# A change to a kernel

A Trainium2 kernel in raw Bass. Each change is traced through the code before it is run; then its result is given, and at the end why.

## The inputs

From the reference program:

~~~python
kernel_name = 'mk_hybrid_d1_jaxref_r8_4f498b'
~~~

The reference program's inputs, by name, type and shape:

~~~text
L0_attn_a_residual: float32 [2, 1024, 128]
L0_attn_a_w_fc: float32 [128, 128]
L0_attn_a_w_proj: float32 [128, 128]
L0_attn_a_ln_g: float32 [128]
L0_attn_a_ln_b: float32 [128]
L0_attn_b_Wq: float32 [128, 128]
L0_attn_b_bq: float32 [128]
L0_attn_b_Wk: float32 [128, 128]
L0_attn_b_bk: float32 [128]
L0_attn_b_Wv: float32 [128, 128]
L0_attn_b_bv: float32 [128]
L0_attn_b_Wbeta: float32 [128, 16]
L0_attn_b_bbeta: float32 [16]
L0_attn_b_Wo: float32 [128, 128]
L0_attn_b_bo: float32 [128]
L0_ffn_W1: float32 [8, 128, 512]
L0_ffn_b1: float32 [8, 512]
L0_ffn_W2: float32 [8, 512, 128]
L0_ffn_b2: float32 [8, 128]
~~~

## The kernel

This version passes the check below.

~~~python
from contextlib import ExitStack
import concourse.bass as bass
from concourse import mybir
ALU = mybir.AluOpType
ACT = mybir.ActivationFunctionType
F32 = mybir.dt.float32
AX_X = mybir.AxisListType.X
P = 128
C = 128
NB = 2
BLK = 8
QT_ = 4
NT = 2
NQ = NT * BLK // QT_
GB = P // NB
NE = 8
FF = 512
FC = FF // P
AH = 4
AD = C // AH
NM = 4
H = 16
D = C // H
RV = 10
R = 2 * D
PW = 3 * C + H
SEG = 16
EPS = 1e-5
TINY = 1e-18
ROUND = 2.0 ** 23
ROUND_S = 1.5 * 2.0 ** 23
Y_STAGES = ("bias2", "bias2ed", "project", "out", "outed")
def spread(own, other):
    s, other, n_other, filling = [], list(other), len(other), False
    for n, stage in enumerate(own):
        s.append(stage)
        filling = stage[0] in ("down", "mix") or filling and stage[0] not in ("weigh", "mixed")
        while n_other - len(other) < n_other * (n + 1) // len(own):
            if filling and other[0][0] in Y_STAGES:
                break
            s.append(other.pop(0))
            while other and (s[-1][0] in ("bias2", "out")
                             or s[-1][0] == "turn" and s[-1][1] in "PQ"):
                s.append(other.pop(0))
    return s + other
def attend(q):
    s = []
    for h in range(AH):
        s += [("score", q, h, m) for m in range(NM)]
        if h:
            s += [("mix", q, h - 1, i) for i in range(QT_)]
    return s + [("mix", q, AH - 1, i) for i in range(QT_)] + [("mixed", q)]
def norm(what, q):
    return [("stats", what, q), ("norm", what, q)]
def turn_x(what, q):
    return [("turn", "x", what, q)]
def route(f):
    return [("route", f), ("turn", "w", f), ("bias2", f), ("bias2ed", f)]
def experts(units, more):
    s, before = [], []
    for unit in units:
        own = [("up", *unit, n) for n in range(2 * FC)] + before
        before = [("down", *unit, n) for n in range(2 * QT_)] + [("weigh", *unit)]
        s += spread(own, more.get(unit, []))
    return s + before
def passes(*fs):
    return [(f, e) for f in fs for e in range(NE)]
def project(q):
    return [("project", q, i) for i in range(QT_)] + [("lengths", q)]
def blocks(t, half):
    s = [("block", t, j, part) for j in range(half * QT_, (half + 1) * QT_) for part in range(4)]
    return s + [("block", t, BLK, 3)] * half
def transfers(t):
    return ([("turn", "P", t, n) for n in range(2)] + [("unfold", t, n) for n in range(2)]
            + [("turn", "Q", t, n) for n in range(2)] + [("add", t)])
def chain(t):
    return [("state", t, g) for g in range(GB if t == 0 else GB - 1)]
def turn_states(t):
    return [("turn", "S", t, n) for n in range(2)] + [("carry", 0)] * (t == 0)
def read(t, half):
    return [("read", t, j) for j in range(half * QT_, (half + 1) * QT_)]
def put_out(t, half):
    return [("turn", "O", t, half), ("out", t, half), ("outed", t, half)]
def mingle(*lists):
    at = [((n + 0.5) / len(l), k, n) for k, l in enumerate(lists) for n in range(len(l))]
    return [lists[k][n] for _, k, n in sorted(at)]
def plan():
    def taken(stages, n):
        out = stages[:n]
        del stages[:n]
        return out
    def recur_in(q, a, c):
        return (norm("D", q) + taken(a, 4) + turn_x("D", q) + project(q) + mingle(taken(a, 8), taken(c, 6))
                + [("roots", q)] + mingle(taken(a, 6), taken(c, 6)) + [("keys", q)])
    s = norm("Y", 0) + norm("Z", 0) + turn_x("Z", 0) + attend(0) + norm("F", 0) + turn_x("F", 0)
    s += experts(passes(0), {(0, 0): route(0), (0, 3): norm("Y", 1), (0, 4): norm("Z", 1), (0, 5): turn_x("Z", 1)})
    m = blocks(0, 0)
    a = attend(1)
    s += recur_in(0, a, [])
    s += mingle(taken(a, 12), taken(m, 6)) + a + norm("F", 1) + turn_x("F", 1)
    more = {(1, u): taken(m, 2) for u in range(NE)}
    more[1, 0] += route(1)
    more[1, 5] += norm("Y", 2)
    more[1, 6] += norm("Z", 2)
    more[1, 7] += turn_x("Z", 2)
    s += experts(passes(1), more)
    m += blocks(0, 1)
    a = attend(2)
    s += recur_in(1, a, [])
    s += mingle(taken(a, 12), taken(m, 6)) + a + norm("F", 2) + turn_x("F", 2)
    more = {(2, u): taken(m, 2) for u in range(6)}
    more[2, 0] += route(2)
    c = chain(0)
    more[2, 5] += transfers(0) + norm("Y", 3)
    more[2, 6] = mingle(norm("Z", 3), taken(c, 9))
    more[2, 7] = turn_x("Z", 3) + taken(c, 9)
    s += experts(passes(2), more)
    m += blocks(1, 0)
    a = attend(3)
    s += recur_in(2, a, c)
    s += mingle(taken(a, 12), taken(m, 7)) + a + norm("F", 3) + turn_x("F", 3)
    more = {(3, u): mingle(taken(m, 3), taken(c, 12)) for u in range(3)}
    more[3, 0] += route(3)
    more[3, 3] = turn_states(0) + read(0, 0)[:2]
    more[3, 4] = read(0, 0)[2:] + put_out(0, 0)
    more[3, 5] = norm("F", 4) + read(0, 1)[:2] + put_out(0, 1)[:0]
    more[3, 6] = turn_x("F", 4) + read(0, 1)[2:] + [("route", 4)]
    more[3, 7] = route(4)[1:] + put_out(0, 1)
    s += experts(passes(3), more)
    m += blocks(1, 1)
    c = chain(1)
    more = {(4, 0): norm("D", 3), (4, 1): turn_x("D", 3) + project(3) + [("roots", 3), ("keys", 3)]}
    for u in range(2, NE):
        more[4, u] = taken(m, 3)
    more[4, 7] += transfers(1) + norm("F", 5) + turn_x("F", 5)
    more[5, 0] = mingle(route(5), taken(c, 12))
    for u in range(1, 4):
        more[5, u] = taken(c, 17)
    more[5, 4] = turn_states(1) + read(1, 0)[:2]
    more[5, 5] = read(1, 0)[2:] + put_out(1, 0)
    more[5, 6] = norm("F", 6) + read(1, 1)[:2]
    more[5, 7] = turn_x("F", 6) + [("route", 6)] + read(1, 1)[2:]
    more[6, 0] = route(6)[1:]
    more[6, 1] = put_out(1, 1)
    more[6, 5] = norm("F", 7)
    more[6, 6] = turn_x("F", 7)
    more[6, 7] = route(7)
    s += experts(passes(4, 5, 6, 7), more)
    return s
def layer_kernel(nc, residual, w_fc, w_proj, ln_g, ln_b, Wq, bq, Wk, bk, Wv, bv, Wbeta, bbeta, Wo, bo,
                 W1, b1, W2, b2, out):
    stages = plan()
    def order(*kinds):
        return {s: n for n, s in enumerate(x for x in stages if x[0] in kinds)}
    norm_no = order("norm")
    turn_no = order("turn")
    turns = 2 + len(turn_no)
    y_no = {}
    for s in stages:
        if s[0] == "mix" and s[2] == s[3] == 0:
            y_no["mix", s[1]] = len(y_no)
        elif s[0] in ("bias2", "project", "out"):
            y_no[s] = len(y_no)
        elif s[0] == "down" and s[3] == 0:
            y_no["down", s[1], s[2]] = len(y_no)
    z_no = {s: n for n, s in enumerate(s for s in stages if s[0] == "score" or s[0] == "up" and s[3] % 2 == 0)}
    state_no, unfold_no, read_no = order("state"), order("unfold"), order("read")
    out_no = order("out")
    with ExitStack() as ctx:
        def sb(name, shape):
            return ctx.enter_context(nc.sbuf_tensor(name, [P, *shape], F32))
        def bank(name):
            return ctx.enter_context(nc.psum_tensor(name, [P, 512], F32))
        def sem(name):
            return ctx.enter_context(nc.semaphore(name))
        X = sb("X", [NB * BLK, C])
        w1 = sb("w1", [NE, FF])
        w2 = sb("w2", [NE, FC, C])
        b1_cols = sb("b1_cols", [NE * FC])
        b2_rows = sb("b2_rows", [C])
        table_k = sb("table_k", [NM, AH, P])
        table_v = sb("table_v", [NM, AD])
        gain = sb("gain", [1])
        shift = sb("shift", [1])
        w_in = sb("w_in", [PW])
        b_in = sb("b_in", [PW])
        w_out = sb("w_out", [C])
        b_out = sb("b_out", [C])
        ones = sb("ones", [P])
        ident = sb("ident", [P])
        numbers = sb("numbers", [NE])
        halves = sb("halves", [QT_])
        stat = sb("stat", [2, QT_, 6])
        mv = sb("mv", [2, QT_, 2])
        var_eps = sb("var_eps", [2, QT_])
        rstd = sb("rstd", [2, QT_])
        YN = sb("YN", [4, QT_, C])
        zT = sb("zT", [2, QT_ * P])
        dT = sb("dT", [2, QT_ * P])
        xT = sb("xT", [2, QT_ * P])
        rt = sb("rt", [8, QT_])
        hit = sb("hit", [QT_, NE])
        wt = sb("wt", [4, QT_, NE])
        wT = sb("wT", [2, QT_ * P])
        hid = sb("hid", [2, 4, 512])
        qkvb = sb("qkvb", [BLK, PW])
        nkb = sb("nkb", [BLK, C])
        beta = sb("beta", [QT_, H])
        kn = sb("kn", [3, QT_, H])
        M = sb("M", [R, H, D])
        tmp = sb("tmp", [R, H, D])
        by_q = sb("by_q", [R, H, D])
        dl = sb("dl", [R, H])
        res = sb("res", [NB, BLK, R, H])
        pT = sb("pT", [D, P])
        qT = sb("qT", [D, P])
        first = sb("first", [NB, D])
        unfolded = sb("unfolded", [2, H, D, NB, SEG])
        ST = sb("ST", [D, P])
        S = sb("S", [D, H, D])
        O = sb("O", [BLK, H, D])
        early = M[:, :, :, :].rearrange("p r h e -> p (r h e)")
        wfc, wproj, b1_rows = (early[:, i * C:(i + 1) * C] for i in range(3))
        wfc4 = early[:, 3 * C:(3 + NM) * C].rearrange("p (m h d) -> p m h d", m=NM, h=AH)
        oT = pT
        TB = [bank(f"TB{i}") for i in range(2)]
        ZB = [bank(f"ZB{i}") for i in range(2)]
        YB = [bank(f"YB{i}") for i in range(2)]
        CB = ctx.enter_context(nc.psum_tensor("CB", [P, NB, GB, D], F32))
        x_in = [sem(f"x_in{q}") for q in range(NQ)]
        consts_in = sem("consts_in")
        w_in_in = sem("w_in_in")
        ff_in = sem("ff_in")
        pool_consts = sem("pool_consts")
        ident_ready = sem("ident_ready")
        var_ready = sem("var_ready")
        eps_added = sem("eps_added")
        rstd_ready = sem("rstd_ready")
        norm_ready = sem("norm_ready")
        wfc4_ready = sem("wfc4_ready")
        turn_full = sem("turn_full")
        turn_used = sem("turn_used")
        z_full = sem("z_full")
        z_used = sem("z_used")
        squared = sem("squared")
        y_full = sem("y_full")
        y_used = sem("y_used")
        route_ready = sem("route_ready")
        keys_ready = sem("keys_ready")
        length2_ready = sem("length2_ready")
        roots_ready = sem("roots_ready")
        m_ready = sem("m_ready")
        m_ready_pool = sem("m_ready_pool")
        dl_ready = sem("dl_ready")
        outer_ready = sem("outer_ready")
        by_q_ready = sem("by_q_ready")
        res_ready = sem("res_ready")
        unfold_zeroed = sem("unfold_zeroed")
        unfold_in = [sem(f"unfold_in{i}") for i in range(2)]
        state_full = sem("state_full")
        state_ready = sem("state_ready")
        o_ready = sem("o_ready")
        stored = sem("stored")
        dve_done = sem("dve_done")
        N_SMALL = 7
        def quad(t, q):
            return t[:, q * QT_:(q + 1) * QT_, :]
        def flat(ap):
            return ap.rearrange("p a b -> p (a b)")
        def x_dram(a, q, b):
            t, half = divmod(q, 2)
            return a[b].rearrange("(t g j) c -> t g j c", t=NT, j=BLK)[t, :, half * QT_:(half + 1) * QT_, :]
        def x_rows(q, b):
            return X[b * GB:(b + 1) * GB, q * QT_:(q + 1) * QT_, :]
        def turned(s):
            return 2 + turn_no[s] + 1
        def updates(t, j):
            return t * (BLK - 1) + j
        block = ctx.enter_context(nc.Block())
        @block.sync
        def _(sp):
            for b in range(NB):
                sp.dma_start(x_rows(0, b), x_dram(residual, 0, b)).then_inc(x_in[0], 16)
            sp.dma_start(wfc, w_fc).then_inc(consts_in, 16)
            sp.dma_start(wproj, w_proj).then_inc(consts_in, 16)
            sp.dma_start(gain[:, :], ln_g.rearrange("(c o) -> c o", o=1)).then_inc(consts_in, 16)
            sp.dma_start(shift[:, :], ln_b.rearrange("(c o) -> c o", o=1)).then_inc(consts_in, 16)
            sp.dma_start(b1_rows[0:NE * FC, :], b1.rearrange("e (c p) -> (e c) p", p=P)).then_inc(consts_in, 16)
            sp.dma_start(b2_rows[0:NE, :], b2).then_inc(consts_in, 16)
            sp.dma_start(b_out[0:1, :], bo.rearrange("(o c) -> o c", o=1)).then_inc(consts_in, 16)
            for q in range(1, NQ):
                for b in range(NB):
                    sp.dma_start(x_rows(q, b), x_dram(residual, q, b)).then_inc(x_in[q], 16)
            for e in range(NE):
                sp.dma_start(w1[:, e, :], W1[e]).then_inc(ff_in, 16)
                sp.dma_start(w2[:, e, :, :], W2[e].rearrange("(c p) d -> p c d", p=P)).then_inc(ff_in, 16)
            at = 0
            for w, bias in ((Wq, bq), (Wk, bk), (Wv, bv), (Wbeta, bbeta)):
                n = w.shape[1]
                sp.dma_start(w_in[:, at:at + n], w).then_inc(w_in_in, 16)
                sp.dma_start(b_in[:, at:at + n],
                             bias.rearrange("(o c) -> o c", o=1).broadcast_to([P, n])).then_inc(w_in_in, 16)
                at += n
            sp.dma_start(w_out[:, :], Wo).then_inc(w_in_in, 16)
            def unfold(t, seg):
                n = t * (GB // SEG) + seg
                if n >= 2:
                    was, part = divmod(n - 2, GB // SEG)
                    last = min((part + 1) * SEG, GB if was == 0 else GB - 1) - 1
                    sp.wait_ge(state_full, state_no["state", was, last] + 1)
                sp.wait_ge(turn_used, turned(("turn", "P", t, 1)))
                for h in range(H):
                    sp.dma_start(unfolded[h * D:(h + 1) * D, n % 2, h, :, :, :],
                                 pT[h:P:H, :, :].rearrange("x e (b g) -> x e b g", b=NB)
                                 [:, :, :, seg * SEG:(seg + 1) * SEG]).then_inc(unfold_in[n % 2], 16)
            sp.wait_ge(unfold_zeroed, 1)
            for s in stages:
                if s[0] == "unfold":
                    unfold(s[1], s[2])
                elif s[0] == "state" and s[2] in (SEG, 2 * SEG):
                    unfold(s[1], s[2] // SEG + 1)
            for q in range(NQ):
                sp.wait_ge(y_used, y_no["down", NQ + q, NE - 1] + 1)
                for b in range(NB):
                    sp.dma_start(x_dram(out, q, b), x_rows(q, b)).then_inc(stored, 16)
            sp.wait_ge(stored, 16 * NQ * NB)
        @block.gpsimd
        def _(pool):
            pool.memset(ident[:, :], 1.0).then_inc(pool_consts, 1)
            pool.wait_ge(pool_consts, 1)
            pool.affine_select(out=ident[:, :], in_=ident[:, :], compare_op=ALU.is_equal, fill=0.0, base=0,
                               pattern=[[-1, P]], channel_multiplier=1).then_inc(ident_ready, 1)
            pool.memset(halves[:, :], -0.5).then_inc(pool_consts, 1)
            pool.wait_ge(pool_consts, 2)
            pool.memset(table_k[:, :, :, :], 0.0)
            pool.memset(ones[:, :], 1.0)
            pool.iota(numbers[:, :], pattern=[[1, NE]], base=0, channel_multiplier=0,
                      allow_small_or_imprecise_dtypes=True)
            pool.memset(ST[:, :, 0:P:GB], 0.0).then_inc(pool_consts, 1)
            unfold_set = False
            for s in stages:
                if s[0] == "stats":
                    n = norm_no["norm", s[1], s[2]]
                    pool.wait_ge(var_ready, n + 1)
                    pool.tensor_scalar(var_eps[:, n % 2, :], mv[:, n % 2, :, 1], EPS, 1.0, ALU.add,
                                       ALU.mult).then_inc(eps_added, 1)
                    pool.wait_ge(eps_added, n + 1)
                    pool.tensor_tensor(rstd[:, n % 2, :], var_eps[:, n % 2, :], halves[:, 0:QT_],
                                       ALU.pow).then_inc(rstd_ready, 1)
                elif s[0] == "block" and s[2] < BLK and s[3] >= 2:
                    b, j, part = s[1:]
                    n = b * BLK + j
                    if part == 2 and j:
                        pool.wait_ge(dl_ready, updates(b, j))
                        pool.tensor_tensor(tmp[:, RV:R, :, :],
                                           dl[:, RV:R, :].rearrange("p r (h o) -> p r h o", o=1)
                                           .to_broadcast([P, R - RV, H, D]),
                                           nkb[:, j, :].rearrange("p (o h e) -> p o h e", o=1, h=H)
                                           .to_broadcast([P, R - RV, H, D]), ALU.mult).then_inc(outer_ready, 1)
                    elif part == 3:
                        if j:
                            pool.wait_ge(by_q_ready, n)
                            pool.wait_ge(outer_ready, updates(b, j))
                            pool.tensor_tensor(M[:, RV:R, :, :], M[:, RV:R, :, :], tmp[:, RV:R, :, :],
                                               ALU.add).then_inc(m_ready_pool, 1)
                            pool.wait_ge(m_ready_pool, updates(b, j))
                        pool.wait_ge(m_ready, n + 1)
                        if n:
                            pool.wait_ge(res_ready, n)
                        pool.tensor_tensor(by_q[:, :, :, :].rearrange("p r h e -> p r (h e)"),
                                           M[:, :, :, :].rearrange("p r h e -> p r (h e)"),
                                           qkvb[:, j, 0:C].rearrange("p (o c) -> p o c", o=1)
                                           .to_broadcast([P, R, C]), ALU.mult).then_inc(by_q_ready, 1)
                if not unfold_set and s[0] == "up":
                    unfold_set = True
                    pool.memset(unfolded[:, :, :, :, :, :], 0.0).then_inc(unfold_zeroed, 1)
        @block.tensor
        def _(pe):
            fills = [0]
            def turn(parts, n):
                bank_ = TB[n % 2]
                if n >= 2:
                    pe.wait_ge(turn_used, n - 1)
                for at, ap, rows, cols in parts:
                    last = pe.transpose(bank_[0:rows, at:at + cols], ap, ident[0:cols, 0:cols])
                last.then_inc(turn_full, 1)
            def y_bank(key):
                n = y_no[key]
                if n >= 2:
                    pe.wait_ge(y_used, n - 1)
                return YB[n % 2]
            pe.wait_ge(ident_ready, 1)
            pe.wait_ge(consts_in, 16 * N_SMALL)
            pe.wait_ge(wfc4_ready, 1)
            turn([(m * P, flat(wfc4[:, m, :, :]), P, P) for m in range(NM)], 0)
            turn([(0, wproj, P, P), (P, b1_rows[0:NE * FC, :], P, NE * FC)], 1)
            pe.wait_ge(pool_consts, 3)
            unfolds = 0
            for s in stages:
                kind = s[0]
                if kind == "turn":
                    n = 2 + turn_no[s]
                    what = s[1]
                    if what == "x":
                        k = norm_no["norm", s[2], s[3]]
                        pe.wait_ge(norm_ready, k + 1)
                        turn([(i * P, YN[:, k % 4, i, :], P, P) for i in range(QT_)], n)
                    elif what == "w":
                        pe.wait_ge(route_ready, s[2] + 1)
                        turn([(i * P, wt[:, s[2] % 4, i, :], NE, P) for i in range(QT_)], n)
                    elif what == "P":
                        pe.wait_ge(m_ready, BLK * (s[2] + 1))
                        pe.wait_ge(m_ready_pool, updates(s[2], BLK - 1))
                        turn([(i * P, flat(M[:, D:R, :, 4 * s[3] + i]), P, P) for i in range(4)], n)
                    elif what == "Q":
                        pe.wait_ge(m_ready, BLK * (s[2] + 1))
                        pe.wait_ge(m_ready_pool, updates(s[2], BLK - 1))
                        turn([(i * P, flat(M[:, 4 * s[3] + i, :, :]), P, P) for i in range(4)], n)
                    elif what == "S":
                        pe.wait_ge(state_ready, GB if s[2] == 0 else 2 * GB)
                        turn([(i * P, ST[:, 4 * s[3] + i, :], P, P) for i in range(4)], n)
                    elif what == "O":
                        pe.wait_ge(o_ready, read_no["read", s[2], 4 * s[3] + 3] + 1)
                        turn([(i * P, O[:, 4 * s[3] + i, :, :].rearrange("p h d -> p (h d)"), P, P)
                              for i in range(4)], n)
                elif kind == "score":
                    q, h, m = s[1:]
                    if h == m == 0:
                        pe.wait_ge(turn_used, turned(("turn", "x", "Z", q)))
                    z = z_no[s]
                    if z >= 2:
                        pe.wait_ge(z_used, z - 1)
                    pe.matmul(ZB[z % 2][:, :], table_k[:, m, h, :], zT[:, q % 2, :], start=True,
                              stop=True).then_inc(z_full, 1)
                elif kind == "mix":
                    q, h, i = s[1:]
                    k = q * AH + h
                    if h == i == 0:
                        y_bank(("mix", q))
                    yb = YB[y_no["mix", q] % 2]
                    if i == 0:
                        pe.wait_ge(squared, NM * (k + 1))
                    for m in range(NM):
                        last = pe.matmul(yb[:, i * C + h * AD:i * C + (h + 1) * AD],
                                         hid[:, k % 2, m, i * P:(i + 1) * P], table_v[:, m, :],
                                         start=(m == 0), stop=(m == NM - 1))
                    if h == AH - 1 and i == QT_ - 1:
                        last.then_inc(y_full, 1)
                elif kind == "bias2":
                    f = s[1]
                    pe.wait_ge(turn_used, turned(("turn", "w", f)))
                    yb = y_bank(s)
                    for i in range(QT_):
                        last = pe.matmul(yb[:, i * C:(i + 1) * C], wT[0:NE, f % 2, i * P:(i + 1) * P],
                                         b2_rows[0:NE, :], start=True, stop=True)
                    last.then_inc(y_full, 1)
                elif kind == "up":
                    f, e, n = s[1:]
                    c, half = divmod(n, 2)
                    if e == 0 and n == 0:
                        pe.wait_ge(ff_in, 16 * 2 * NE)
                        pe.wait_ge(turn_used, turned(("turn", "x", "F", f)))
                    z = z_no["up", f, e, 2 * c]
                    if z >= 2 and not half:
                        pe.wait_ge(z_used, z - 1)
                    cols = slice(half * 2 * P, (half + 1) * 2 * P)
                    last = pe.matmul(ZB[z % 2][:, cols], w1[:, e, c * P:(c + 1) * P], xT[:, f % 2, cols],
                                     start=True, stop=True)
                    if half:
                        last.then_inc(z_full, 1)
                elif kind == "down":
                    f, e, n = s[1:]
                    i, half = divmod(n, 2)
                    u = f * NE + e
                    if n == 0:
                        y_bank(("down", f, e))
                        pe.wait_ge(z_used, z_no["up", f, e, 2 * FC - 2] + 1)
                    yb = YB[y_no["down", f, e] % 2]
                    for c in range(half * FC // 2, (half + 1) * FC // 2):
                        last = pe.matmul(yb[:, i * C:(i + 1) * C], hid[:, u % 2, c, i * P:(i + 1) * P],
                                         w2[:, e, c, :], start=(c == 0), stop=(c == FC - 1))
                    if n == 2 * QT_ - 1:
                        last.then_inc(y_full, 1)
                elif kind == "project":
                    q, i = s[1:]
                    if i == 0:
                        pe.wait_ge(w_in_in, 16 * 9)
                        pe.wait_ge(turn_used, turned(("turn", "x", "D", q)))
                    pe.matmul(y_bank(s)[:, 0:PW], dT[:, q % 2, i * P:(i + 1) * P], w_in[:, :], start=True,
                              stop=True).then_inc(y_full, 1)
                elif kind == "add":
                    t = s[1]
                    pe.wait_ge(turn_used, turned(("turn", "Q", t, 1)))
                    if t:
                        pe.wait_ge(state_ready, GB)
                    for b in range(NB):
                        pe.matmul(CB[:, b, :, :], ident[:, :],
                                  qT[:, :, b * GB:(b + 1) * GB].rearrange("p d g -> p g d"),
                                  start=True, stop=True)
                elif kind == "state":
                    t, g = s[1:]
                    n = t * (GB // SEG) + g // SEG
                    if g % SEG == 0:
                        pe.wait_ge(unfold_in[n % 2], 16 * H * (n // 2 + 1))
                    if t or g:
                        pe.wait_ge(state_ready, t * (GB + 1) + g)
                    for b in range(NB):
                        last = pe.matmul(CB[:, b, g, :],
                                         unfolded[:, n % 2, :, :, b, g % SEG].rearrange("p h e -> p (h e)"),
                                         ST[:, :, b * GB + g], start=False, stop=True, skip_group_check=True)
                    last.then_inc(state_full, 1)
                elif kind == "out":
                    b, n = s[1:]
                    pe.wait_ge(turn_used, turned(("turn", "O", b, n)))
                    yb = y_bank(s)
                    for i in range(QT_):
                        pe.matmul(yb[:, i * C:(i + 1) * C], ones[0:1, :], b_out[0:1, :], start=True, stop=False)
                        last = pe.matmul(yb[:, i * C:(i + 1) * C], oT[:, n * QT_ + i, :], w_out[:, :],
                                         start=False, stop=True)
                    last.then_inc(y_full, 1)
        @block.scalar
        def _(act):
            act.wait_ge(pool_consts, 3)
            act.wait_ge(turn_full, 1)
            for h in range(AH):
                rows = slice(h * AD, (h + 1) * AD)
                last = act.activation(table_k[rows, :, h, :], TB[0][rows, :].rearrange("p (m c) -> p m c", m=NM),
                                      ACT.Copy)
            last.then_inc(turn_used, 1)
            act.wait_ge(turn_full, 2)
            act.activation(table_v[:, :, :], TB[1][:, 0:C].rearrange("p (m d) -> p m d", m=NM), ACT.Copy)
            act.activation(b1_cols[:, :], TB[1][:, P:P + NE * FC], ACT.Copy).then_inc(turn_used, 1)
            for s in stages:
                kind = s[0]
                if kind == "turn":
                    n = 2 + turn_no[s]
                    act.wait_ge(turn_full, n + 1)
                    tb = TB[n % 2]
                    four = tb[:, :].rearrange("p (i t) -> p i t", i=4)
                    what = s[1]
                    if what == "x" and s[2] == "Z":
                        act.wait_ge(consts_in, 16 * N_SMALL)
                        ins = act.activation(zT[:, s[3] % 2, :], tb[:, :], ACT.Identity, bias=shift[:, 0:1],
                                             scale=gain[:, 0:1])
                    elif what == "x" and s[2] == "F":
                        ins = act.activation(xT[:, s[3] % 2, :], tb[:, :], ACT.Copy)
                    elif what == "x":
                        ins = act.activation(dT[:, s[3] % 2, :], tb[:, :], ACT.Copy)
                    elif what == "w":
                        ins = act.activation(wT[0:NE, s[2] % 2, :], tb[0:NE, :], ACT.Copy)
                    elif what == "P":
                        ins = act.activation(pT[:, 4 * s[3]:4 * s[3] + 4, :], four, ACT.Copy)
                    elif what == "Q":
                        ins = act.activation(qT[:, 4 * s[3]:4 * s[3] + 4, :], four, ACT.Copy)
                    elif what == "S":
                        ins = act.activation(S[:, 4 * s[3]:4 * s[3] + 4, :, :],
                                             tb[:, :].rearrange("p (d h e) -> p d h e", d=4, h=H), ACT.Copy)
                    elif what == "O":
                        ins = act.activation(oT[:, 4 * s[3]:4 * s[3] + 4, :], four, ACT.Copy)
                    ins.then_inc(turn_used, 1)
                elif kind == "score":
                    q, h, m = s[1:]
                    k = q * AH + h
                    z = z_no[s]
                    act.wait_ge(z_full, z + 1)
                    act.activation(hid[:, k % 2, m, :], ZB[z % 2][:, :], ACT.Relu).then_inc(z_used, 1)
                    for n in range(max(m - 1, 0), m + (m == NM - 1)):
                        act.wait_ge(z_used, z + 1 + n - m)
                        act.activation(hid[:, k % 2, n, :], hid[:, k % 2, n, :], ACT.Square).then_inc(squared, 1)
                elif kind == "up" and s[3] % 2:
                    f, e, c = s[1], s[2], s[3] // 2
                    u = f * NE + e
                    z = z_no["up", f, e, 2 * c]
                    act.wait_ge(z_full, z + 1)
                    n = e * FC + c
                    act.activation(hid[:, u % 2, c, :], ZB[z % 2][:, :], ACT.Relu,
                                   bias=b1_cols[:, n:n + 1]).then_inc(z_used, 1)
                elif kind == "roots":
                    q = s[1]
                    if q:
                        act.wait_ge(keys_ready, q)
                    act.wait_ge(length2_ready, q + 1)
                    act.activation(beta[:, :, :], qkvb[:, (q % 2) * QT_:(q % 2 + 1) * QT_, 3 * C:PW], ACT.Sigmoid)
                    act.activation(kn[:, 1, :, :], kn[:, 0, :, :], ACT.Sqrt).then_inc(roots_ready, 1)
                elif kind == "state":
                    t, g = s[1:]
                    act.wait_ge(state_full, state_no[s] + 1)
                    to = ST[:, :, g + 1:P:GB].rearrange("p d b -> p b d") if g < GB - 1 else first[:, :, :]
                    act.activation(to, CB[:, :, g, :], ACT.Copy).then_inc(state_ready, 1)
                elif kind == "carry":
                    act.wait_ge(turn_full, 2 + turn_no["turn", "S", 0, 1] + 1)
                    act.wait_ge(state_ready, GB)
                    act.activation(ST[:, :, 0:P:GB].rearrange("p d b -> p b d"), first[:, :, :], ACT.Copy)\
                       .then_inc(state_ready, 1)
        @block.vector
        def _(dve):
            links = [0]
            def link(ins):
                links[0] += 1
                ins.then_inc(dve_done, 1)
                dve.wait_ge(dve_done, links[0])
            dve.wait_ge(consts_in, 16 * N_SMALL)
            for m in range(NM):
                last = dve.tensor_copy(wfc4[:, m, :, :], wfc[:, m * AD:(m + 1) * AD]
                                       .rearrange("p (o d) -> p o d", o=1).to_broadcast([P, AH, AD]))
            last.then_inc(wfc4_ready, 1)
            dve.wait_ge(pool_consts, 3)
            for s in stages:
                kind = s[0]
                if kind == "stats":
                    what, q = s[1:]
                    n = norm_no["norm", what, q]
                    if what == "Y":
                        dve.wait_ge(x_in[q], 16 * NB)
                    src = YN[:, norm_no["norm", "Y", q] % 4, :, :] if what == "Z" else quad(X, q % NQ)
                    for i in range(QT_):
                        last = dve.bn_stats(stat[:, n % 2, i, :], src[:, i, :])
                    link(last)
                    for i in range(QT_):
                        last = dve.bn_aggr(mv[:, n % 2, i, :], stat[:, n % 2, i, :])
                    last.then_inc(var_ready, 1)
                elif kind == "norm":
                    what, q = s[1:]
                    n = norm_no[s]
                    src = YN[:, norm_no["norm", "Y", q] % 4, :, :] if what == "Z" else quad(X, q % NQ)
                    dve.wait_ge(rstd_ready, n + 1)
                    old = [t for t in turn_no if t[1] == "x" and norm_no["norm", t[2], t[3]] == n - 4]
                    if old:
                        dve.wait_ge(turn_full, 2 + turn_no[old[0]] + 1)
                    for i in range(QT_):
                        last = dve.tensor_scalar(YN[:, n % 4, i, :], src[:, i, :], mv[:, n % 2, i, 0:1],
                                                 rstd[:, n % 2, i:i + 1], ALU.subtract, ALU.mult)
                    last.then_inc(norm_ready, 1)
                    dve.wait_ge(norm_ready, n + 1)
                    if what == "Y":
                        link(dve.tensor_tensor(flat(quad(X, q)), flat(quad(X, q)), flat(YN[:, n % 4, :, :]),
                                               ALU.add))
                elif kind in ("mixed", "bias2ed", "outed"):
                    if kind == "mixed":
                        y, q = y_no["mix", s[1]], s[1]
                    elif kind == "bias2ed":
                        y, q = y_no["bias2", s[1]], s[1] % NQ
                    else:
                        y, q = y_no["out", s[1], s[2]], 2 * s[1] + s[2]
                    dve.wait_ge(y_full, y + 1)
                    link_to = dve.tensor_tensor(flat(quad(X, q)), flat(quad(X, q)), YB[y % 2][:, :], ALU.add)
                    link_to.then_inc(y_used, 1)
                    dve.wait_ge(y_used, y + 1)
                elif kind == "route":
                    f = s[1]
                    y = YN[:, norm_no["norm", "F", f] % 4, :, :]
                    sm, ab, rd, up_, fl, ng, t8, hh = (rt[:, i, :] for i in range(8))
                    link(dve.tensor_tensor(sm, y[:, :, 0], y[:, :, 1], ALU.add))
                    link(dve.scalar_tensor_tensor(out=ab, in0=sm, scalar=-1.0, in1=sm, op0=ALU.mult, op1=ALU.max))
                    link(dve.tensor_scalar(rd, ab, ROUND, None, ALU.add))
                    link(dve.tensor_scalar(rd, rd, ROUND, None, ALU.subtract))
                    link(dve.tensor_tensor(up_, rd, ab, ALU.is_gt))
                    link(dve.tensor_tensor(fl, rd, up_, ALU.subtract))
                    link(dve.tensor_scalar(ng, sm, 0.0, -2.0, ALU.is_lt, ALU.mult))
                    link(dve.scalar_tensor_tensor(out=hh, in0=ng, scalar=1.0, in1=fl, op0=ALU.add, op1=ALU.mult))
                    link(dve.tensor_scalar(t8, hh, 1.0 / NE, None, ALU.mult))
                    link(dve.tensor_scalar(rd, t8, ROUND_S, None, ALU.add))
                    link(dve.tensor_scalar(rd, rd, ROUND_S, None, ALU.subtract))
                    link(dve.tensor_tensor(up_, rd, t8, ALU.is_gt))
                    link(dve.tensor_tensor(fl, rd, up_, ALU.subtract))
                    link(dve.scalar_tensor_tensor(out=hh, in0=fl, scalar=-float(NE), in1=hh, op0=ALU.mult,
                                                  op1=ALU.add))
                    link(dve.tensor_tensor(hit[:, :, :],
                                           hh.rearrange("p (i o) -> p i o", o=1).to_broadcast([P, QT_, NE]),
                                           numbers[:, :].rearrange("p (o e) -> p o e", o=1)
                                           .to_broadcast([P, QT_, NE]), ALU.is_equal))
                    w = wt[:, f % 4, :, :]
                    link(dve.tensor_scalar(hit[:, :, :], hit[:, :, :], 0.5, None, ALU.mult))
                    if f >= 4:
                        dve.wait_ge(turn_full, 2 + turn_no["turn", "w", f - 4] + 1)
                    dve.tensor_tensor(w[:, :, 1:NE], hit[:, :, 1:NE], hit[:, :, 0:NE - 1], ALU.add)
                    dve.tensor_tensor(w[:, :, 0:1], hit[:, :, 0:1], hit[:, :, NE - 1:NE], ALU.add)\
                       .then_inc(route_ready, 1)
                    dve.wait_ge(route_ready, f + 1)
                elif kind == "weigh":
                    f, e = s[1:]
                    y = y_no["down", f, e]
                    dve.wait_ge(y_full, y + 1)
                    for i in range(QT_):
                        xq = X[:, (f % NQ) * QT_ + i, :]
                        last = dve.scalar_tensor_tensor(out=xq, in0=YB[y % 2][:, i * C:(i + 1) * C],
                                                        scalar=wt[:, f % 4, i, e:e + 1], in1=xq, op0=ALU.mult,
                                                        op1=ALU.add)
                    last.then_inc(y_used, 1)
                    dve.wait_ge(y_used, y + 1)
                elif kind == "project":
                    q, i = s[1:]
                    y = y_no[s]
                    dve.wait_ge(y_full, y + 1)
                    dve.tensor_tensor(qkvb[:, (q % 2) * QT_ + i, :], YB[y % 2][:, 0:PW], b_in[:, :], ALU.add)\
                       .then_inc(y_used, 1)
                    dve.wait_ge(y_used, y + 1)
                elif kind == "lengths":
                    q = s[1]
                    js = slice((q % 2) * QT_, (q % 2 + 1) * QT_)
                    k3 = qkvb[:, js, C:2 * C]
                    t4 = tmp[:, 0:QT_, :, :].rearrange("p a b e -> p (a b e)")
                    link(dve.tensor_tensor(t4.rearrange("p (j c) -> p j c", j=QT_), k3, k3, ALU.mult))
                    dve.tensor_reduce(flat(kn[:, 0, :, :]), t4.rearrange("p (a e) -> p a e", e=D), AX_X, ALU.add)\
                       .then_inc(length2_ready, 1)
                    dve.wait_ge(length2_ready, q + 1)
                elif kind == "keys":
                    q = s[1]
                    js = slice((q % 2) * QT_, (q % 2 + 1) * QT_)
                    k4 = qkvb[:, js, C:2 * C].rearrange("p j (h e) -> p j h e", h=H)
                    dve.wait_ge(roots_ready, q + 1)
                    link(dve.tensor_scalar(kn[:, 1, :, :], kn[:, 1, :, :], TINY, None, ALU.max))
                    link(dve.reciprocal(kn[:, 2, :, :], kn[:, 1, :, :]))
                    link(dve.tensor_tensor(kn[:, 2, :, :], kn[:, 2, :, :], kn[:, 0, :, :], ALU.mult))
                    link(dve.tensor_tensor(kn[:, 2, :, :], kn[:, 2, :, :], kn[:, 1, :, :], ALU.add))
                    link(dve.tensor_scalar(kn[:, 2, :, :], kn[:, 2, :, :], 0.5, 1e-6, ALU.mult, ALU.add))
                    link(dve.reciprocal(kn[:, 2, :, :], kn[:, 2, :, :]))
                    def over_row(a):
                        return a.rearrange("p j (h o) -> p j h o", o=1).to_broadcast([P, QT_, H, D])
                    link(dve.tensor_tensor(k4, k4, over_row(kn[:, 2, :, :]), ALU.mult))
                    link(dve.tensor_scalar(kn[:, 0, :, :], beta[:, :, :], -1.0, None, ALU.mult))
                    dve.tensor_tensor(nkb[:, js, :].rearrange("p j (h e) -> p j h e", h=H), k4,
                                      over_row(kn[:, 0, :, :]), ALU.mult).then_inc(keys_ready, 1)
                    dve.wait_ge(keys_ready, q + 1)
                elif kind == "block":
                    b, j, part = s[1:]
                    m3 = M[:, :, :, :].rearrange("p r h e -> p r (h e)")
                    t3 = tmp[:, :, :, :].rearrange("p r h e -> p r (h e)")
                    if part == 0:
                        if j == 0:
                            link(dve.tensor_copy(dl[:, D:R, :],
                                                 qkvb[:, j, C:2 * C].rearrange("p (h d) -> p d h", h=H)))
                        else:
                            if j > 1:
                                dve.wait_ge(m_ready_pool, updates(b, j - 1))
                            k_j = qkvb[:, j, C:2 * C].rearrange("p (o c) -> p o c", o=1).to_broadcast([P, R, C])
                            link(dve.tensor_tensor(t3, m3, k_j, ALU.mult))
                    elif part == 1:
                        v_j = qkvb[:, j, 2 * C:3 * C].rearrange("p (h d) -> p d h", h=H)
                        if j == 0:
                            link(dve.tensor_scalar(dl[:, 0:D, :], v_j, -1.0, None, ALU.mult))
                        else:
                            link(dve.tensor_reduce(flat(dl[:, :, :]),
                                                   tmp[:, :, :, :].rearrange("p r h e -> p (r h) e"), AX_X, ALU.add))
                            dve.tensor_tensor(dl[:, 0:D, :], dl[:, 0:D, :], v_j, ALU.subtract)\
                               .then_inc(dl_ready, 1)
                            dve.wait_ge(dl_ready, updates(b, j))
                    elif part == 2:
                        if j == 0 and b:
                            dve.wait_ge(turn_full, 2 + turn_no["turn", "Q", b - 1, 1] + 1)
                        to, rows = (M, R) if j == 0 else (tmp, RV)
                        link(dve.tensor_tensor(to[:, 0:rows, :, :],
                                               dl[:, 0:rows, :].rearrange("p r (h o) -> p r h o", o=1)
                                               .to_broadcast([P, rows, H, D]),
                                               nkb[:, j, :].rearrange("p (o h e) -> p o h e", o=1, h=H)
                                               .to_broadcast([P, rows, H, D]), ALU.mult))
                    else:
                        n = b * BLK + j
                        if j:
                            dve.wait_ge(by_q_ready, n)
                            dve.tensor_reduce(flat(res[:, b, j - 1, :, :]),
                                              by_q[:, :, :, :].rearrange("p r h e -> p (r h) e"), AX_X,
                                              ALU.add).then_inc(res_ready, 1)
                            dve.wait_ge(res_ready, n)
                        if j == 0:
                            rows = M[:, D:R, :, :].rearrange("p r h e -> p (r h e)")
                            for e in range(D):
                                diag = rows[:, e * C + e:(e + 1) * C:D]
                                last = dve.tensor_scalar(diag, diag, 1.0, None, ALU.add)
                        elif j < BLK:
                            last = dve.tensor_tensor(m3[:, 0:RV, :], m3[:, 0:RV, :], t3[:, 0:RV, :], ALU.add)
                        if j < BLK:
                            last.then_inc(m_ready, 1)
                            dve.wait_ge(m_ready, n + 1)
                elif kind == "read":
                    b, j = s[1:]
                    if j == 0:
                        dve.wait_ge(turn_used, turned(("turn", "S", b, 1)))
                        if b:
                            dve.wait_ge(turn_full, 2 + turn_no["turn", "O", b - 1, 1] + 1)
                    t4 = tmp[:, 0:D, :, :]
                    back = res[:, b, j, D:R, :].rearrange("p e (o h) -> p o h e", o=1).to_broadcast([P, D, H, D])
                    o_j = O[:, j, :, :].rearrange("p h d -> p d h")
                    link(dve.tensor_tensor(t4, S[:, :, :, :], back, ALU.mult))
                    link(dve.tensor_reduce(o_j, t4, AX_X, ALU.add))
                    dve.tensor_tensor(o_j, o_j, res[:, b, j, 0:D, :], ALU.add).then_inc(o_ready, 1)
                    dve.wait_ge(o_ready, read_no[s] + 1)
_INS = ["L0_attn_a_residual", "L0_attn_a_w_fc", "L0_attn_a_w_proj", "L0_attn_a_ln_g", "L0_attn_a_ln_b",
        "L0_attn_b_Wq", "L0_attn_b_bq", "L0_attn_b_Wk", "L0_attn_b_bk", "L0_attn_b_Wv", "L0_attn_b_bv",
        "L0_attn_b_Wbeta", "L0_attn_b_bbeta", "L0_attn_b_Wo", "L0_attn_b_bo",
        "L0_ffn_W1", "L0_ffn_b1", "L0_ffn_W2", "L0_ffn_b2"]
def kernel(**inputs):
    import numpy as _np
    import concourse.bacc as _bacc
    from concourse import mybir as _mybir
    from concourse.bass_utils import run_bass_kernel_spmd as _run
    nc = _bacc.Bacc("TRN2", target_bir_lowering=False, num_devices=1)
    arrays, args = {}, []
    for name in _INS:
        a = _np.ascontiguousarray(inputs[name])
        arrays[f"in_{name}"] = a
        args.append(nc.dram_tensor(f"in_{name}", a.shape, _mybir.dt.from_np(a.dtype), kind="ExternalInput").ap())
    shape = inputs["L0_attn_a_residual"].shape
    args.append(nc.dram_tensor("out_0", shape, _mybir.dt.float32, kind="ExternalOutput").ap())
    layer_kernel(nc, *args)
    r = _run(nc, [arrays], core_ids=[0])
    return r.results[0]["out_0"]
~~~

## The check

Each version is built for the chip and then run in the instruction-level simulator with its race detector on. The run must end, and the outputs must be finite and agree with the reference within bounds. A version can fail by a data race, a semaphore race, a deadlock, NaN or inf, wrong values, a read of memory that it has not written, or a refusal by the build. The simulator fills memory that was never written with NaN and refuses most reads of bytes that still belong to an earlier tile.

## Change 1, to the kernel above

~~~diff
--- before.py
+++ after.py
@@ -56,12 +56,12 @@
     return [("turn", "x", what, q)]
 def route(f):
     return [("route", f), ("turn", "w", f), ("bias2", f), ("bias2ed", f)]
-def experts(units, more):
+def experts(units, more, after={}):
     s, before = [], []
     for unit in units:
         own = [("up", *unit, n) for n in range(2 * FC)] + before
         before = [("down", *unit, n) for n in range(2 * QT_)] + [("weigh", *unit)]
-        s += spread(own, more.get(unit, []))
+        s += spread(own, more.get(unit, [])) + after.get(unit, [])
     return s + before
 def passes(*fs):
     return [(f, e) for f in fs for e in range(NE)]
@@ -111,41 +111,44 @@
     more = {(2, u): taken(m, 2) for u in range(6)}
     more[2, 0] += route(2)
     c = chain(0)
-    more[2, 5] += transfers(0) + norm("Y", 3)
-    more[2, 6] = mingle(norm("Z", 3), taken(c, 9))
+    more[2, 5] = mingle(more[2, 5], norm("Y", 3))
+    more[2, 6] = transfers(0) + norm("Z", 3)
     more[2, 7] = turn_x("Z", 3) + taken(c, 9)
     s += experts(passes(2), more)
     m += blocks(1, 0)
     a = attend(3)
     s += recur_in(2, a, c)
-    s += mingle(taken(a, 12), taken(m, 7)) + a + norm("F", 3) + turn_x("F", 3)
-    more = {(3, u): mingle(taken(m, 3), taken(c, 12)) for u in range(3)}
+    s += mingle(taken(a, 12), taken(m, 7), taken(c, 4)) + a + norm("F", 3) + turn_x("F", 3)
+    more = {(3, u): mingle(taken(m, 3), taken(c, 13 if u else 1)) for u in range(4)}
     more[3, 0] += route(3)
-    more[3, 3] = turn_states(0) + read(0, 0)[:2]
-    more[3, 4] = read(0, 0)[2:] + put_out(0, 0)
-    more[3, 5] = norm("F", 4) + read(0, 1)[:2] + put_out(0, 1)[:0]
-    more[3, 6] = turn_x("F", 4) + read(0, 1)[2:] + [("route", 4)]
-    more[3, 7] = route(4)[1:] + put_out(0, 1)
+    more[3, 4] = turn_states(0) + read(0, 0)[:2]
+    more[3, 5] = read(0, 0)[2:] + put_out(0, 0)
+    more[3, 6] = norm("F", 4) + read(0, 1)[:3]
+    more[3, 7] = read(0, 1)[3:] + turn_x("F", 4) + [("route", 4)]
     s += experts(passes(3), more)
     m += blocks(1, 1)
     c = chain(1)
-    more = {(4, 0): norm("D", 3), (4, 1): turn_x("D", 3) + project(3) + [("roots", 3), ("keys", 3)]}
-    for u in range(2, NE):
+    s += norm("D", 3)
+    more = {}
+    after = {(4, 0): turn_x("D", 3) + project(3) + [("roots", 3)]}
+    more[4, 1] = route(4)[1:] + [("keys", 3)] + put_out(0, 1)
+    for u in range(2, 7):
         more[4, u] = taken(m, 3)
-    more[4, 7] += transfers(1) + norm("F", 5) + turn_x("F", 5)
-    more[5, 0] = mingle(route(5), taken(c, 12))
-    for u in range(1, 4):
-        more[5, u] = taken(c, 17)
-    more[5, 4] = turn_states(1) + read(1, 0)[:2]
-    more[5, 5] = read(1, 0)[2:] + put_out(1, 0)
-    more[5, 6] = norm("F", 6) + read(1, 1)[:2]
-    more[5, 7] = turn_x("F", 6) + [("route", 6)] + read(1, 1)[2:]
-    more[6, 0] = route(6)[1:]
+    last = m.pop()
+    after[4, 6] = m + transfers(1)
+    more[4, 7] = norm("F", 5) + [last] + turn_x("F", 5)
+    more[5, 0] = mingle(taken(c, 10), route(5))
+    for u in range(1, 5):
+        more[5, u] = taken(c, 12)
+    more[5, 5] = c + turn_states(1) + read(1, 0)[:2]
+    more[5, 6] = read(1, 0)[2:] + put_out(1, 0)
+    more[5, 7] = norm("F", 6) + read(1, 1)[:1] + turn_x("F", 6) + [("route", 6)]
+    more[6, 0] = route(6)[1:] + read(1, 1)[1:]
     more[6, 1] = put_out(1, 1)
     more[6, 5] = norm("F", 7)
     more[6, 6] = turn_x("F", 7)
     more[6, 7] = route(7)
-    s += experts(passes(4, 5, 6, 7), more)
+    s += experts(passes(4, 5, 6, 7), more, after)
     return s
 def layer_kernel(nc, residual, w_fc, w_proj, ln_g, ln_b, Wq, bq, Wk, bk, Wv, bv, Wbeta, bbeta, Wo, bo,
                  W1, b1, W2, b2, out):
@@ -257,6 +260,7 @@
         res_ready = sem("res_ready")
         unfold_zeroed = sem("unfold_zeroed")
         unfold_in = [sem(f"unfold_in{i}") for i in range(2)]
+        unfold_in_pool = [sem(f"unfold_in_pool{i}") for i in range(2)]
         state_full = sem("state_full")
         state_ready = sem("state_ready")
         o_ready = sem("o_ready")
@@ -276,6 +280,17 @@
             return 2 + turn_no[s] + 1
         def updates(t, j):
             return t * (BLK - 1) + j
+        def unfold(engine, done, t, seg, heads):
+            n = t * (GB // SEG) + seg
+            if n >= 2:
+                was, part = divmod(n - 2, GB // SEG)
+                last = min((part + 1) * SEG, GB if was == 0 else GB - 1) - 1
+                engine.wait_ge(state_full, state_no["state", was, last] + 1)
+            engine.wait_ge(turn_used, turned(("turn", "P", t, 1)))
+            for h in heads:
+                engine.dma_start(unfolded[h * D:(h + 1) * D, n % 2, h, :, :, :],
+                                 pT[h:P:H, :, :].rearrange("x e (b g) -> x e b g", b=NB)
+                                 [:, :, :, seg * SEG:(seg + 1) * SEG]).then_inc(done[n % 2], 16)
         block = ctx.enter_context(nc.Block())
         @block.sync
         def _(sp):
@@ -302,23 +317,12 @@
                              bias.rearrange("(o c) -> o c", o=1).broadcast_to([P, n])).then_inc(w_in_in, 16)
                 at += n
             sp.dma_start(w_out[:, :], Wo).then_inc(w_in_in, 16)
-            def unfold(t, seg):
-                n = t * (GB // SEG) + seg
-                if n >= 2:
-                    was, part = divmod(n - 2, GB // SEG)
-                    last = min((part + 1) * SEG, GB if was == 0 else GB - 1) - 1
-                    sp.wait_ge(state_full, state_no["state", was, last] + 1)
-                sp.wait_ge(turn_used, turned(("turn", "P", t, 1)))
-                for h in range(H):
-                    sp.dma_start(unfolded[h * D:(h + 1) * D, n % 2, h, :, :, :],
-                                 pT[h:P:H, :, :].rearrange("x e (b g) -> x e b g", b=NB)
-                                 [:, :, :, seg * SEG:(seg + 1) * SEG]).then_inc(unfold_in[n % 2], 16)
             sp.wait_ge(unfold_zeroed, 1)
             for s in stages:
                 if s[0] == "unfold":
-                    unfold(s[1], s[2])
+                    unfold(sp, unfold_in, s[1], s[2], range(0, H, 2))
                 elif s[0] == "state" and s[2] in (SEG, 2 * SEG):
-                    unfold(s[1], s[2] // SEG + 1)
+                    unfold(sp, unfold_in, s[1], s[2] // SEG + 1, range(0, H, 2))
             for q in range(NQ):
                 sp.wait_ge(y_used, y_no["down", NQ + q, NE - 1] + 1)
                 for b in range(NB):
@@ -371,6 +375,10 @@
                                            M[:, :, :, :].rearrange("p r h e -> p r (h e)"),
                                            qkvb[:, j, 0:C].rearrange("p (o c) -> p o c", o=1)
                                            .to_broadcast([P, R, C]), ALU.mult).then_inc(by_q_ready, 1)
+                elif s[0] == "unfold":
+                    unfold(pool, unfold_in_pool, s[1], s[2], range(1, H, 2))
+                elif s[0] == "state" and s[2] in (SEG, 2 * SEG):
+                    unfold(pool, unfold_in_pool, s[1], s[2] // SEG + 1, range(1, H, 2))
                 if not unfold_set and s[0] == "up":
                     unfold_set = True
                     pool.memset(unfolded[:, :, :, :, :, :], 0.0).then_inc(unfold_zeroed, 1)
@@ -501,7 +509,8 @@
                     t, g = s[1:]
                     n = t * (GB // SEG) + g // SEG
                     if g % SEG == 0:
-                        pe.wait_ge(unfold_in[n % 2], 16 * H * (n // 2 + 1))
+                        pe.wait_ge(unfold_in[n % 2], 16 * H // 2 * (n // 2 + 1))
+                        pe.wait_ge(unfold_in_pool[n % 2], 16 * H // 2 * (n // 2 + 1))
                     if t or g:
                         pe.wait_ge(state_ready, t * (GB + 1) + g)
                     for b in range(NB):
~~~

### Trace

1. Hunks in order.
 - `experts` gains `after`, appended behind `spread(...)`.
 - `plan()` is reordered. It moves transfers(0), chain(0), turn_states, reads, put_out(0,1), D3, project(3), keys(3), transfers(1), chain(1) and route 4 to 6. This touches YB, TB, CB, tmp, pT/oT, S, O, M and YN through stage order.
 - New semaphores `unfold_in_pool[0..1]`.
 - `unfold` becomes shared, with `engine`, `done` and `heads`.
 - SP issues the even heads; Pool issues the odd heads at the same stages.
 - PE's `state` waits on both semaphores, each for `16 * H // 2 * (n // 2 + 1)`.

2. Stage counts, t=0. `blocks(0,1)` has 17 entries. Six go after recur_in(1), leaving 11. Units (2,0) to (2,4) take 10, and (2,5) takes block(0,8,3). The mingle gives stats Y3, block(0,8,3), norm Y3. transfers(0) follows in (2,6), after every block of t=0, so `pe.wait_ge(m_ready, BLK * (s[2] + 1))` refers to earlier stages only.
 chain(0) has 64 states: 9 in (2,7), 6+6 in recur_in(2), 4 in the mingle, leaving 39. Then 1, 13, 13 and 12 in (3,0) to (3,3). None is left at turn_states(0) in (3,4), where PE waits for state_ready 64.
 blocks(1,0): 7, then 3, 3, 3, and an empty list in (3,3), which `mingle` accepts.

3. Stage counts, t=1. Seventeen blocks: units 2 to 6 of pass 4 take 15. `last` is block(1,8,3), and `m` holds block(1,7,3). `after[4, 6]` runs block(1,7,3) before transfers(1); that block brings m_ready to 16 and m_ready_pool to updates(1,7)=14, exactly what turn P and Q wait for. The later block(1,8,3) only reduces `by_q` into `res`, so PE's reads of M are not disturbed. chain(1) has 63 states: 10, four times 12, then 5 in (5,5). state_ready is then 64+1+63=128, which turn S 1 waits for.

4. Could a Y stage fall between a down group and its weigh? DVE's `dve.wait_ge(y_used, y + 1)` would then hang. The tight case is (5,0): ten states mingled with route(5) give 14 entries, with bias2 at index 8 and bias2ed at 12. After the eight ups, 14*8//17=6 are placed. Index 8 first becomes due at own n=10, a down; `filling` breaks there until weigh. At weigh the rest is released, bias2, states, bias2ed, before the next up. The order matches y_no.
 (4,1) has 7 entries: bias2 comes due at n=4, an up, and draws bias2ed with it; `out` comes due at n=14 during filling, so it and outed follow weigh. (6,0) places bias2 and bias2ed at n=5, an up. (5,6) holds `out` until weigh.
 `after[4, 0]` follows ups only, since `before` starts empty in this call; `after[4, 6]` has no Y stage. The counts agree.

5. Pool's DMA writes `unfolded`, which Pool also memsets. SP has `sp.wait_ge(unfold_zeroed, 1)`; Pool has no such wait. Is the memset ordered before the DMA? Pool waits for `turn_used` of turn P. That came from ACT after turn_full, and PE issued turn P after `m_ready_pool` reached 7, from Pool instructions behind the memset. Completion of a later Pool instruction needs every core, and each core takes instructions FIFO, as the Trainium skill's GPSIMD reference describes, so the memset has landed on all cores. The wait on turn_used closes this indirectly.

6. Semaphores of the split. SP and Pool each issue 8 heads of 16, 128 per segment. PE needs 128 for n=0 and 1, 256 for n=2, 384 for n=4. Could two segments on one parity mix? Segment n+2 is issued only after `state_full` of segment n's last state: n=2 needs state 15, n=4 needs state 47, n=6 needs (1,15). PE ran those after the whole count of segment n, so no partial count can pass. The DMA page of the Trainium skill warns that increments of DMAs in flight together mix below the full count; here only the full count is awaited.
 The heads write disjoint partitions. Both engines read pT after `turn_used`. Source and destination are both [8, 8, 2, 16] fp32 in SBUF, with no cast, which a Pool-issued DMA accepts.

7. Does Pool's blocking make a cycle? At state(0,16) it waits for state 15, at state 32 for state 31, and at unfold for turn P: all earlier stages. Every engine walks the same list, and the work for those waits needs Pool items earlier still. No cycle forms.

8. Aliases and reuse.
 - pT/oT: turn O of t=0 follows all states of t=0, whose unfold counts PE awaited. out(0,1) in (4,1) precedes turn P of t=1 in PE order, and ACT overwrites pT only after its turn_full. O of t=1 comes after state (1,48)'s waits.
 - S: turn S 1 follows turn O (0,1), which waits for o_ready of the last t=0 read.
 - O: read(1,0) waits for turn_full of O (0,1).
 - CB: add(1) waits for state_ready 64; each state waits for ACT's preceding read, so PE and ACT do not meet in a CB bank.
 - tmp: `lengths` uses rows 0 to 3 and `read` rows 0 to 7. No block is between its parts at (4,0), (3,4) to (3,7) or from (5,5), so they do not clobber block data.
 - qkvb: project(3) writes rows 4 to 7 after block(0,8,3) awaited by_q 8, and before blocks(1,1).

9. Norm order is still F3, F4, D3, F5, F6, F7, indices 14 to 19; D3 replaces Z3's slot after its turn. X quarters: D3 follows weigh(3,7); F4 follows outed(0,0); F5 in (4,7) follows outed(0,1) in (4,1); F6 and F7 follow outed(1,0) and outed(1,1). keys(3) follows roots(3) and precedes block(1,4). route(4) precedes its turn w and weigh(4,0).

10. Weighing: no fault found. The riskiest new access is Pool's DMA into its own memset buffer, closed by the `turn_used` wait behind `m_ready_pool`; the next is the Y order in (5,0), closed by the `filling` break. The forecast is a pass.

Verdict before the run: it passes the check (chance of passing: 87 in 100).

### Result

The version passed the check.

## Why change 1 passed

A near version deadlocked:

~~~text
DeadlockException: Deadlock detected!
simulate(): machine quiescent with 21 timeline(s) still parked — deadlock:
  core 0 I-175: parked on SemWait { wait: SyncWait { sync_type: semaphore, id: 120, ant_name: Some("y_used"), wait_mode: sem_ge_imm, wait_value: Some(78), wait_reg: None }, receive_overhead_ns: 0 }
  core 0 I-2938: parked on SemWait { wait: SyncWait { sync_type: semaphore, id: 137, ant_name: Some("state_ready"), wait_mode: sem_ge_imm, wait_value: Some(128), wait_reg: None }, receive_overhead_ns: 12 }
[cut]
~~~

From that version to this one:

~~~diff
--- before.py
+++ after.py
@@ -139,5 +139,5 @@
     more[4, 7] = norm("F", 5) + [last] + turn_x("F", 5)
     more[5, 0] = mingle(taken(c, 10), route(5))
-    for u in range(1, 6):
+    for u in range(1, 5):
         more[5, u] = taken(c, 12)
     more[5, 5] = c + turn_states(1) + read(1, 0)[:2]
~~~

The stage list must contain all 63 states of `chain(1)`, because PE's turn "S" for t=1 waits on `state_ready` for `2 * GB` = 128. That value is 64 from `chain(0)`, 1 from `("carry", 0)` and 63 from `chain(1)`. This rule comes from the code.

`taken` deletes what it hands out. Here (5,0) takes 10, `for u in range(1, 5):` takes 12 four times, and `more[5, 5] = c + turn_states(1) + read(1, 0)[:2]` receives the last 5: 10 + 48 + 5 = 63.

In the near version `range(1, 6)` also runs u = 5. That trip moves the last 5 states into `more[5, 5]`, and the next line assigns the same key again with `c` now empty. The 5 states leave the plan on every engine, so `state_ready` ends at 64 + 1 + 58 = 123.

The message shows I-2938 parked on `state_ready` at 128, likely PE's wait in that turn. I-175, parked on `y_used` at 78, is likely SP waiting before the output DMAs of quarter 1, behind the stalled PE.

The split DMAs also hold. Each engine posts 8 × 16 = 128 per segment, which equals `16 * H // 2` on each semaphore. Pool's DMAs follow its own memset through `turn_used`, which follows `m_ready_pool`.

The trace in hindsight. The forecast was right. Step 3 decided it: "10, four times 12, then 5 in (5,5)" and 64+1+63=128 are the sums that the near version breaks. The pass supports, in the simulator, the closing of step 5 (memset before Pool's DMA), step 6 (128 per engine per segment) and step 4 (Y order in (5,0)). Step 10 ranked Pool's DMA into its memset buffer and the Y order in (5,0) as riskiest and did not name the overwrite of `more[5, 5]` as the delicate line. A run on a chip: not run.

To carry over. When a change redistributes a list through a consuming helper such as `taken`, add up the pieces against the wait that expects the whole list, and check that no key filled in a loop is assigned again afterwards without the entries it already holds.
